# A change to a kernel

A Trainium2 kernel in Tile. Each change is traced through the code before it is run; then its result is given, and at the end why.

## The inputs

From the reference program:

~~~python
kernel_name = 'mk_adj_resnorm_d4_adj_128_351ec7'
~~~

The reference program's inputs, by name, type and shape:

~~~text
x: float32 [4096, 128]
adj: float32 [4096, 4096]
L0_gnn_W: float32 [128, 128]
L0_gnn_a: float32 [256, 1]
L1_gnn_W0: float32 [3, 128, 256]
L1_gnn_b0: float32 [256]
L1_gnn_W1: float32 [3, 256, 128]
L1_gnn_b1: float32 [128]
L2_gnn_weight: float32 [128, 128]
L2_gnn_att_src: float32 [1, 4, 32]
L2_gnn_att_dst: float32 [1, 4, 32]
L2_gnn_bias: float32 [128]
L3_gnn_W_self: float32 [128, 128]
L3_gnn_W_neigh: float32 [128, 128]
~~~

## The kernel

This version passes the check below. Parts that the changes do not touch are left out, as marked.

~~~python
from collections import deque
from contextlib import ExitStack
import numpy as np
import concourse.bass as bass
import concourse.tile as tile
from concourse import mybir
from concourse.masks import make_identity
from concourse._compat import with_exitstack
F32 = mybir.dt.float32
BF16 = mybir.dt.bfloat16
I32 = mybir.dt.int32
U16 = mybir.dt.uint16
# ... lines 13 to 17 left out
P = 128
IB = 512
TB = IB // P
# ... lines 21 to 26 left out
NEAR = 6
QT = 3
SLOTS = QT * P
MOST = 24
REST = MOST - NEAR
PAIRED = [0, 1, 2]
LAST = [0, 1]
# ... lines 34 to 37 left out
def adj_resnorm_d4(ctx: ExitStack, tc: tile.TileContext, x_in, xT_in, adj, adjT, pairs, diag_in, w0g, w0gT, a0, w1a, b1a,
                   w1b, b1b, w2, w2T, att_src, att_dst, b2, w3s, w3n, out):
    nc = tc.nc
    N, F = x_in.shape
    NT = N // P
# ... lines 43 to 49 left out
    state = ctx.enter_context(tc.tile_pool(name="state", bufs=1))
# ... lines 51 to 77 left out
    def later_inputs():
        for t, src in ((B1A, b1a), (B1B, b1b), (W2, w2), (ATS, att_src.rearrange("o h f -> (h f) o")),
                       (ATD, att_dst.rearrange("o h f -> (h f) o")), (B2R, b2.to_broadcast([P, F])), (W2S[:, 0:F], w2T),
                       (W3[:, 0, :], w3n), (W3[:, 1, :], w3s)):
            tc.keep_in_program_order(nc.sync.dma_start(t, src))
    def later_constants(psum, name):
        with tc.tile_pool(name="setup", bufs=1) as pool:
            att = pool.tile([P, 2, H], F32, name="att")
            nc.vector.memset(att, 0.0)
            for h in range(H):
                hp = slice(h * FO, (h + 1) * FO)
                for s, v in enumerate((ATS, ATD)):
                    tc.keep_in_program_order(nc.vector.tensor_copy(att[hp, s, h:h + 1], v[hp, :]))
# ... lines 91 to 96 left out
            rows = pool.tile([96, H], F32, name="rows")
            nc.vector.tensor_reduce(rows, ident[0:96, :].rearrange("p (q c) -> p c q", q=4)[:, 0:H, 0:3], AX.X, ALU.add)
            nc.vector.tensor_copy(selD, rows[:, :, None].to_broadcast([96, H, P]))
            tc.keep_in_program_order(nc.vector.tensor_tensor(W3[:, 1, :], W3[:, 1, :], ident, ALU.add))
# ... lines 101 to 112 left out
    def chunk(pool, src, ib, c, name="chunk", pinned=False):
        t = pool.tile([P, TB, IB], F32, name=name)
        r = nc.sync.dma_start(t, src[ib, c])
        if pinned:
            tc.keep_in_program_order(r)
# ... lines 118 to 233 left out
    def layer0(ld, ps_acc, ps_tr, ps_mm):
        with tc.tile_pool(name="l0", bufs=1) as l0, tc.tile_pool(name="l0w", bufs=2) as l0w, \
                tc.tile_pool(name="l0k", bufs=3) as l0k, \
                tc.tile_pool(name="ps_den", bufs=2, space=PSUM) as ps_den:
# ... lines 238 to 261 left out
            def masks(a, pinned=False):
                pos = l0w.tile([P, TB, IB], BF16, name="pos", bufs=5)
                r = nc.vector.tensor_scalar(pos, a, 0.0, None, op0=ALU.is_gt)
                if pinned:
                    tc.keep_in_program_order(r)
# ... lines 267 to 296 left out
            takes = deque()
            def first_list(i, a):
                top, at = firsts
                rows = a
                if i < NB - 1:
                    while takes:
                        takes.popleft()()
                    rows = x[:, i % 2 * (NT // 2):(i % 2 + 1) * (NT // 2), :].rearrange("p (k t) f -> p k (t f)", k=TB)
                    nc.scalar.copy(rows, a)
                def take(k):
                    row = rows[:, k, :]
# ... lines 308 to 311 left out
                    nc.vector.max_index(at[:, k, i, :], top[:, k, i, :], row)
                for k in range(TB):
                    takes.append(lambda k=k: take(k))
                if i == NB - 1:
                    while takes:
                        takes.popleft()()
# ... lines 318 to 321 left out
            def in_order(r):
                if ordered:
                    if ordered[-1] is not None:
# ... lines 325 to 360 left out
            def scores(i, pe):
# ... lines 362 to 364 left out
                sums = columns(parts)
                nc.vector.tensor_copy(e[:, tb], sums[:, :, 0])
                nc.vector.tensor_copy(den[:, tb], sums[:, :, 1])
                nc.vector.tensor_copy(degrees[0][:, tb], sums[:, :, 2])
# ... lines 369 to 376 left out
            for i in range(2):
# ... lines 378 to 380 left out
                known = []
                for n, j in enumerate(order):
# ... lines 383 to 398 left out
                    elif takes and i and n > 1:
                        takes.popleft()()
# ... lines 401 to 403 left out
                    if j <= i and p is None and n > 0:
                        p = ps_acc.tile([P, IB], F32, name="pacc")
                    if j < i:
                        known.append((j, a))
                    while n > 0 and known:
                        j, a = known.pop(0)
# ... lines 410 to 414 left out
            def sums_of(i, j, pe, first, last, pool=ld, name="chunk"):
# ... lines 416 to 421 left out
                elif takes:
                    takes.popleft()()
# ... lines 424 to 427 left out
            for i in range(2, NB):
# ... lines 429 to 437 left out
                def sums(group, first=False):
                    got = []
                    for n, j in enumerate(group):
# ... lines 441 to 444 left out
                        else:
                            got.append(sums_of(i, j, pe, first and n == 0, j == i and i in (2, NB - 1)))
                        if i == 2 and first:
                            keep_busy(lambda k: got[-1][2][:, k, :], TB)
                    if first and len(waiting) == 2:
                        keep(*waiting[1], rest[2], True)
                    return got
                def products(got, before=0):
                    for n, (j, a, _) in enumerate(got):
# ... lines 454 to 461 left out
                products(sums(groups[0], True), 1)
                second = sums(groups[1])
# ... lines 464 to 469 left out
                for n, group in enumerate(groups[2:], 3):
                    got = sums(group)
                    products(got)
                    if n == len(groups):
                        above_product(*owed[-1], kept[owed[-1]])
                        rest = (i, p, pe, got[-1][1], got[-1][2])
# ... lines 476 to 478 left out
                if i == 7:
                    tc.keep_in_program_order(nc.sync.dma_start(x, x_in.rearrange("(t p) f -> p t f", p=P)))
# ... lines 481 to 484 left out
            def finish(i):
                tb = slice(i * TB, (i + 1) * TB)
                nc.vector.tensor_add(den[:, tb], columns(edges[:, i * IB:(i + 1) * IB])[:, :, 1], den[:, tb])
                z = small.tile([P, TB], F32, name="z")
                nc.vector.tensor_scalar_max(z, den[:, tb], 1e-27)
                nc.vector.reciprocal(z, z)
                nc.vector.scalar_tensor_tensor(z, den[:, tb], 0.0, z, op0=ALU.is_gt, op1=ALU.mult)
                q = transpose4(ps_tr, "ptr", lambda k: numT[:, (i * TB + k) * P:(i * TB + k + 1) * P], in_order)
                for k in range(TB):
                    t = i * TB + k
                    nc.vector.scalar_tensor_tensor(x[:, t, :], q[:, k, :], z[:, k:k + 1], x[:, t, :],
                                                   op0=ALU.mult, op1=ALU.add)
                    stats(x[:, t, :], t)
            again = [(i, j) for i in range(NB - 3) for j in range(i + 3, NB)]
            finished, todo, ends = [], [], []
            rows = {}
            def step(after=0):
                if len(ends) > after:
                    i = ends.pop(0)
                    if i is not None:
                        normalize_x(i, ps_tr, "ptr", in_order)
                if todo:
                    finished.append(todo.pop(0))
                    finish(finished[-1])
# ... lines 509 to 511 left out
            for g in range(0, len(again), 2):
                got = []
                for i, j in again[g:g + 2]:
                    a = chunk(ld, adjT, i, j)
                    if j == i + 3:
                        rows[i] = (ps_mm.tile([P, IB], F32, name="pmm") if i == 1 else ps_den.tile([P, IB], F32, name="pden")), None
                    edge_sums(rows[i][0], masks(a), j, xp, j == i + 3, j == NB - 1)
                    got.append((i, j, a))
# ... lines 520 to 524 left out
                for n, (i, j, a) in enumerate(got):
# ... lines 526 to 528 left out
                    if j == i + 3:
                        rows[i] = rows[i][0], ps_acc.tile([P, IB], F32, name="pacc")
                    product(rows[i][1], j, a, j == i + 3, j == NB - 1)
                    if j == 3:
                        scores(NB - 1, rest[2])
                    if j == NB - 1:
                        add(i, rows[i][1], rows[i][0])
# ... lines 536 to 544 left out
            while todo or ends:
# ... lines 546 to 560 left out
    def network(usual):
        with ExitStack() as whole:
            enter = lambda **kw: whole.enter_context(tc.tile_pool(reuse_waits="tile", **kw))
            with ExitStack() as first, ExitStack() as l1h_pool:
                ps_acc, ps_tr, ps_mm = [first.enter_context(tc.tile_pool(name=n, bufs=2, space=PSUM, reuse_waits="tile"))
# ... lines 566 to 619 left out
                pairs = {c: lists.pairs(c) for c in PAIRED} if usual else {}
                def fetch(c, n):
                    for _ in range(n):
                        next(pairs[c], None)
                made = lists.build(0) if usual else None
                done = []
                def beside_first(ib, n, c, a):
                    if 0 < c < FAR[0] or ib in LAST and c in FAR:
                        lists.take(ib, c, a)
                    if (len(done), n) in ((1, 0), (1, 4), (2, 0)):
                        next(made)
                    if len(done) > 2 and n == 3:
                        tc.keep_in_program_order(lists.pause(t1[:, done[-1] * TB, 0:1]))
                        fetch(0, TB * 9 // 4)
                for ib, blk, p in propagate(lambda jt: x[:, jt, :], finished, seen=beside_first, blocks=[2, 3, 0, 4, 5, 1, 6, 7]):
# ... lines 635 to 637 left out
                    done.append(ib)
                    if usual:
                        lists.store(2, ib, t1)
                v = state.tile([P, NT, F], F32, name="v")
                def t2_of(t2T, p, cols):
                    return nc.vector.scalar_tensor_tensor(t2T, p, 2.0, xT[:, cols], op0=ALU.mult, op1=ALU.subtract)
                def second_end(ib, t2T):
                    blk = slice(ib * IB, (ib + 1) * IB)
                    for hh in range(HH):
                        ph = ps_mm.tile([P, IB], F32, name="pmm")
                        for k, r in enumerate((xT[:, blk], t1T[:, blk], t2T)):
                            nc.tensor.matmul(ph, W1A[:, k, hh * P:(hh + 1) * P], r, start=k == 0, stop=k == 2)
                        elu(hT[:, hh, blk], ph, B1A[:, hh:hh + 1], B1N[:, hh:hh + 1])
                    q = ps_tr.tile([P, TB, F], F32, name="ptr")
                    for k in range(TB):
                        for hh in range(HH):
# ... lines 654 to 661 stand in the diff
                    t2T = l1w.tile([P, IB], F32, name="t2T")
                    r = t2_of(t2T, p, blk)
                    if usual:
                        lists.chained(r)
                    second_end(ib, t2T)
                t1_pool.close()
                w = state.tile([P, NT, F], F32, name="w", tag="yn")
# ... lines 669 to 675 stand in the diff
                def times_w1(p, ib):
                    for hh in range(HH):
                        nc.tensor.matmul(p, W1B[:, HH + hh, :], hT[:, hh, ib * IB:(ib + 1) * IB], start=False, stop=False)
                for ib, blk, p in propagate(lambda jt: v[:, jt, :], beside=times_w1, seen=third, blocks=[b for b in range(NB) if not usual or b not in PAIRED]):
                    lvT = l1w.tile([P, IB], F32, name="t2T")
                    nc.scalar.copy(lvT, p)
                    q = transpose4(ps_tr, "ptr", lambda k: lvT[:, k * P:(k + 1) * P])
# ... lines 683 to 688 stand in the diff
                        nc.tensor.matmul(ph, wd[:, hh, :], hT[:, hh, blk], start=hh == 0, stop=hh == HH - 1)
                    nc.scalar.copy(h0T[:, blk], ph)
            if usual:
                sparse_layers(enter, lists, w, h0T)
                return
            factors = enter(name="factors", bufs=1)
            rdeg = factors.tile([P, NT], F32, name="rdeg")
            es = factors.tile([P, NT, H], F32, name="es")
            cs = factors.tile([P, NT, H], F32, name="cs")
            deg = factors.tile([P, NT, NW + 1], F32, name="deg")
            ps_nd = enter(name="ps_nd", bufs=1, space=PSUM)
            ps_a = [enter(name="ps_a", bufs=1, space=PSUM)]
            ps_p = enter(name="ps_p", bufs=1, space=PSUM)
# ... lines 702 to 707 left out
            def block_end(ib, p):
# ... lines 709 to 743 left out
                for half in range(2):
# ... lines 745 to 755 left out
                    for pn, at in zip(pns, range(half + 1 - len(pns), half + 1)):
                        two = slice(ib * TB + 2 * at, ib * TB + 2 * at + 2)
                        nc.scalar.activation(cs[:, two, :], pn[:, :, F:F + H], AF.Exp, scale=0.2)
                        nc.scalar.activation(es[:, two, :], pn[:, :, F:F + H], AF.Exp, scale=0.8)
                        for k in range(2):
                            t = ib * TB + 2 * at + k
# ... lines 762 to 784 left out
            class Pass:
                def __init__(self, blocks, heads):
# ... lines 787 to 790 left out
                    self.D, self.made = None, 0
                    self.sums = ps_nd
# ... lines 793 to 813 left out
                def targets(self, parts=range(4)):
                    if self.D is None:
                        self.D = l2w.tile([P, 4, IB], F32, name="D", bufs=2)
                    size = 2 if self is passes[2] else 1
                    for some in (parts[i:i + size] for i in range(0, len(parts), size)):
                        ds = []
                        for q, (pool, name) in zip(some, ((ps_x, "px"), (ps_p, "pp"))):
# ... lines 821 to 824 left out
                        for q, d in zip(some, ds):
                            nc.scalar.copy(self.D[:, q, :], d)
                            self.made += 1
                def step(self, nt, a, ap):
                    assert self.made == 4
# ... lines 830 to 837 left out
                    if self.wide:
                        t, t2 = flat(tau), flat(tau2)
                        only = self is passes[1] and layer1_done
# ... lines 841 to 850 left out
                def product(self, is_den, nt, r):
                    if nt == 0 and is_den:
                        self.den = self.sums.tile([P, IB], F32, name="den")
                    elif nt == 0:
                        self.num = self.sums.tile([P, IB], F32, name="num")
                    acc = self.den if is_den else self.num
                    for q, (head, _) in enumerate(self.parts):
                        nc.tensor.matmul(acc[32 * q:32 * q + 32, :], weights(nt, head, is_den), r[:, q, :],
                                         start=nt == 0, stop=nt == NT - 1)
                    if nt == NT - 1:
                        if is_den:
                            self.nd = (acc3[:, 0:WB].rearrange("p (q i) -> p q i", q=2) if self is passes[1]
                                       else l2w.tile([P, 2, IB], F32, name="nd"))
                        nc.scalar.copy(self.nd[:, int(is_den), :], acc)
                def finish(self):
                    more = (ps_p, "pp") if self in passes[0:2] else (ps_nd, "den") if self is passes[-1] else None
                    turn = lambda pool, name, i: transpose4(pool, name, lambda k: self.nd[:, i, k * P:(k + 1) * P])
                    if self in passes[2:-1]:
                        yield
                    q = turn(ps_x, "px", 1)
                    if more:
                        qn = turn(*more, 0)
                    yield
                    rd = small.tile([P, TB, 4], F32, name="rd")
                    nc.vector.reciprocal(rd, q.rearrange("p k (g f) -> p k g f", f=FO)[:, :, :, 0])
                    if not more:
                        qn = turn(ps_x, "px", 0)
                        yield
                    z = l2w.tile([P, TB, 4, FO], F32, name="z")
                    nc.vector.tensor_mul(z.rearrange("p k q f -> p (k q) f"), qn.rearrange("p k (g f) -> p (k g) f", f=FO),
                                         rd.rearrange("p k g -> p (k g)")[:, :, None].to_broadcast([P, TB * 4, FO]))
                    n, f = len(self.blocks), slice(self.heads[0] * FO, (self.heads[-1] + 1) * FO)
                    for i, b in enumerate(self.blocks):
                        xb = x[:, b * TB:(b + 1) * TB, f].rearrange("p k (h f) -> p k h f", f=FO)
                        eng = nc.vector if self is passes[-1] else nc.gpsimd
                        eng.tensor_tensor(xb, z.rearrange("p k (h b) f -> p k h b f", b=n)[:, :, :, i, :], xb, ALU.add)
                    yield
# ... lines 888 to 923 left out
            def layer3_product(blocks):
                first, last = blocks[0] == 0, blocks[-1] == NB - 1
                done = None
                for ib in range(NB):
                    parts = 2 if last and ib == NB - 1 else 1
                    n = IB // parts
                    for lo in range(0, IB, n):
# ... lines 931 to 933 left out
                        for c in blocks:
                            if lo == 0:
                                a = chunk(ld, adjT, ib, c)
                            for k in range(TB):
# ... lines 938 to 940 left out
                                if done and k == 1:
                                    layer3_out(done)
                                    done = None
# ... lines 944 to 948 left out
                        if last:
                            done = range((ib * IB + lo) // P, (ib * IB + lo + n) // P)
                        yield True
                if done:
                    layer3_out(done)
# ... lines 954 to 976 left out
            with tc.manual_schedule(engines={mybir.EngineType.PE, mybir.EngineType.DVE, mybir.EngineType.Activation,
                                             mybir.EngineType.Pool}):
                chains = deque()
                pieces = deque()
                behind = deque()
# ... lines 982 to 985 left out
                passes[0].sums = ps_first
                todo = deque((p, nt) for nt in range(NT) for p in passes[0:2])
                todo += [(p, nt) for p in passes[2:] for nt in range(NT)]
                ahead = None
                def one(queue):
                    while queue:
                        r = next(queue[0], None)
                        if r is not None or queue[0].gi_frame is not None:
                            return r
                        queue.popleft()
# ... lines 996 to 1000 left out
                def load():
                    nonlocal ahead
                    if todo and todo[0][0] is not passes[1]:
                        ahead = todo[0][0].load(todo[0][1])
                def step():
                    this, nt = todo.popleft()
# ... lines 1007 to 1009 left out
                    if nt == NT - 1 and this is passes[0]:
                        chains.append(passes[2].targets())
                def num(this, nt, tau2):
                    this.product(False, nt, tau2)
                    if nt == NT - 1 and this is not passes[-1]:
                        if this is passes[0]:
                            first_sums.close()
                            ps_a.append(enter(name="ps_a2", bufs=1, space=PSUM))
                        chains.append(this.finish())
                        if this.heads[-1] == H - 1:
                            chains.append(layer3_blocks(this.blocks))
                            chains.append(start_product(this.blocks))
                            if this is passes[1]:
# ... lines 1023 to 1026 left out
                def products():
                    if len(behind) > 2:
                        this, nt, _, tau2 = behind.popleft()
                        num(this, nt, tau2)
                    this, nt, tau, tau2 = behind.popleft()
                    this.product(True, nt, tau)
                    num(this, nt, tau2)
                    this, nt, tau, _ = behind[0]
                    this.product(True, nt, tau)
                for ib in range(NB):
# ... lines 1037 to 1039 left out
                    for first, last in zip(cuts, cuts[1:]):
# ... lines 1041 to 1052 left out
                        if last == NB:
                            end = block_end(ib, p)
                            next(end)
# ... lines 1056 to 1064 left out
                credit = 0.0
                wait = False
                while todo:
# ... lines 1068 to 1073 left out
                    if todo[0] == (passes[1], NT - 1):
                        while passes[2].made < 4:
# ... lines 1076 to 1088 left out
                    credit = min(credit + (2.0 if todo and todo[0][0].wide else 3.4), 6.0) if pieces else 0.0
                    while credit >= 1.0 and pieces and not wait:
                        credit -= 1.0
                        wait = one(pieces)
                this, nt, _, tau2 = behind.popleft()
# ... lines 1094 to 1097 left out
                for chain in (this.finish(), layer3_blocks(this.blocks)):
                    for _ in chain:
                        one(pieces)
                while pieces:
                    one(pieces)
            for _ in layer3_product(this.blocks):
# ... lines 1104 to 1108 left out
            call = getattr(self.engine, name)
            return lambda *a, **kw: self.pin(call(*a, **kw))
    class Lists:
        def __init__(self, whole, first, layer, own_entries):
            enter = lambda **kw: whole.enter_context(tc.tile_pool(reuse_waits="tile", **kw))
            self.keep = keep = enter(name="lists", bufs=1)
            self.psum = first.enter_context(tc.tile_pool(name="ps_u", bufs=2, space=PSUM, reuse_waits="tile"))
            dram = enter(name="dram", bufs=1, space=bass.MemoryType.DRAM)
            self.table = dram.tile([N + 1, F + H], F32, name="table")
            self.table_early = dram.tile([N + 1, F + H], F32, name="table_early")
            self.tables = [dram.tile([N + 1, F], F32, name=f"rows{n}") for n in range(3)]
            self.spread = dram.tile([NB, P, TB * SLOTS], BF16, name="spread")
            self.top = state.tile([P, NT, NB, 8], F32, name="top", tag="dv")
# ... lines 1122 to 1127 stand in the diff
            self.where = keep.tile([P, NT, QT], I32, name="where")
            units = len(PAIRED) * TB
            self.back = keep.tile([P, units, NEAR + QT], F32, name="back")
            self.into = keep.tile([P, units, QT], F32, name="into_column")
            self.column = keep.tile([P, TB], I32, name="column")
            self.tile_column = keep.tile([P, TB, QT], I32, name="tile_column")
            self.bad = keep.tile([P, 4, NB], F32, name="bad")
            self.iota = keep.tile([P, P], F32, name="iota")
            self.slot = keep.tile([P, SLOTS], F16, name="slot")
            self.place = keep.tile([P, TB, QT], F32, name="place")
            self.first = keep.tile([P, NB, 8], F32, name="first")
            self.own = keep.tile([P, 1], F32, name="own")
            self.below = keep.tile([P, P], BF16, name="below")
            self.row = keep.tile([P, TB, QT], I32, name="row")
            flat = lambda t: t.rearrange("p s r -> p (s r)") if len(t.shape) > 2 else t
            with tc.tile_pool(name="lists_i", bufs=1) as pool:
# ... lines 1144 to 1161 left out
                for rows in self.tables:
                    nc.scalar.dma_start(rows[N:N + 1, :], zero)
# ... lines 1164 to 1168 left out
            self.work = layer.enter_context(tc.tile_pool(name="lists_w", bufs=1, reuse_waits="tile"))
            self.both_at = self.work.tile([P, units, NEAR + QT], I32, name="both_at")
            self.both = self.work.tile([P, units, NEAR + QT, 2], F32, name="both_ways")
        def chained(self, r):
            if self.last is not None:
# ... lines 1174 to 1177 left out
        def take(self, ib, c, a, pinned=False):
            pin = self.chained if pinned else lambda r: r
            for k in range(TB):
# ... lines 1181 to 1188 left out
                pin(nc.vector.max_index(self.at[:, t - TB, ib, :], self.top[:, t, ib, :], row))
# ... lines 1190 to 1193 left out
        def build(self, c, pinned=False):
            pin = tc.keep_in_program_order if pinned else lambda r: r
# ... lines 1196 to 1198 left out
            top, found_at = (self.top[:, ts], self.at[:, (c - 1) * TB:c * TB]) if c else firsts
            flat = lambda t: t.rearrange("p k s r -> p (k s r)")
            rows = lambda t: t.rearrange("p k s r -> p k (s r)")
# ... lines 1202 to 1209 left out
            vector.tensor_reduce(deg, rows(there), AX.X, ALU.add)
# ... lines 1211 to 1214 left out
            vector.tensor_tensor(rows(key), rows(key), self.first.rearrange("p s r -> p (s r)")[:, None, :].to_broadcast([P, TB, NB * 8]), ALU.add)
            vector.tensor_mul(flat(key), flat(key), flat(there))
            pairs = top.rearrange("p k s r -> p (k s) r")
            vector.tensor_reduce(self.bad[:, 0, c:c + 1], pairs[:, :, 7], AX.X, ALU.max)
            vector.tensor_tensor(twice, pairs[:, :, 0:7], pairs[:, :, 1:8], ALU.is_equal)
            vector.tensor_mul(twice, twice, pairs[:, :, 1:8])
            vector.tensor_reduce(self.bad[:, 1, c:c + 1], twice, AX.XY, ALU.max)
            for k in range(TB):
                row, left = rows(key)[:, k], rows(there)[:, k]
# ... lines 1224 to 1241 left out
            at = work.tile([P, TB, SLOTS], BF16, name="spread")
            for k in range(TB):
                vector.tensor_scalar(at[:, k], self.slot, base[:, k:k + 1], None, op0=ALU.is_ge)
                vector.scalar_tensor_tensor(at[:, k], self.slot, end[:, k:k + 1], at[:, k], op0=ALU.is_lt, op1=ALU.mult)
            nc.scalar.dma_start(self.spread[c], at.rearrange("p k s -> p (k s)"))
            vector.tensor_reduce(self.bad[:, 3, c:c + 1], end, AX.X, ALU.max)
            for k in range(TB if c not in PAIRED else 0):
                same = work.tile([P, NEAR, NB * 8], F32, name="same", bufs=1)
                vector.tensor_tensor(same, best[:, k, 0:NEAR][:, :, None].to_broadcast([P, NEAR, NB * 8]),
                                        rows(key)[:, k][:, None, :].to_broadcast([P, NEAR, NB * 8]), ALU.is_equal)
                vector.tensor_tensor(same, same, rows(top)[:, k][:, None, :].to_broadcast([P, NEAR, NB * 8]), ALU.mult)
# ... lines 1253 to 1256 left out
            for k in range(TB):
                for j in range(QT):
                    pin(nc.tensor.matmul(u[:, k, j, :], at[:, k, j * P:(j + 1) * P], rec[:, k, :], start=True, stop=True))
# ... lines 1260 to 1274 left out
            if c in PAIRED:
                n = PAIRED.index(c)
                us = slice(n * TB, (n + 1) * TB)
                at = self.both_at[:, us]
                vector.tensor_copy(one(self.into[:, us]), u[:, :, 2 * REST])
                vector.tensor_scalar(at, self.source[:, ts], N - 1, 9, op0=ALU.bitwise_and, op1=ALU.logical_shift_left)
# ... lines 1281 to 1283 left out
                vector.tensor_tensor(at[:, :, 0:QT], at[:, :, 0:QT], own, ALU.bitwise_or)
                vector.tensor_tensor(at[:, :, QT:], at[:, :, QT:], self.column[:, :, None].to_broadcast([P, TB, NEAR]), ALU.bitwise_or)
                vector.tensor_scalar(at, at, n << 21, None, op0=ALU.bitwise_or)
                yield
                return
            where = self.where[:, ts]
            high = work.tile([P, TB, QT], I32, name="high", bufs=1)
            source = work.tile([P, TB, QT], I32, name="from", bufs=1)
            vector.tensor_copy(source, self.source[:, ts, 0:QT])
            vector.tensor_copy(one(where), u[:, :, 2 * REST])
            vector.tensor_scalar(where, where, 11, c << 18, op0=ALU.logical_shift_left, op1=ALU.bitwise_or)
            vector.tensor_scalar(high, source, 7 << 9, 12, op0=ALU.bitwise_and, op1=ALU.logical_shift_left)
            vector.tensor_tensor(where, where, high, ALU.bitwise_or)
            vector.tensor_scalar(high, source, IB - 1, None, op0=ALU.bitwise_and)
            vector.tensor_tensor(where, where, high, ALU.bitwise_or)
            vector.tensor_tensor(where, where, self.row, ALU.bitwise_or)
# ... lines 1300 to 1306 stand in the diff
                for j in range(QT):
                    yield self.by_index(self.value[:, t, j:j + 1], flat, self.where[:, t, j:j + 1])
        def pairs(self, c):
            flat = pairs.rearrange("c s i e -> (c s i) e")
            n = PAIRED.index(c)
            for u in range(n * TB, (n + 1) * TB):
                for j in range(NEAR + QT):
                    yield self.by_index(self.both[:, u, j, :], flat, self.both_at[:, u, j:j + 1])
        def paired(self, c):
            n = PAIRED.index(c)
            us, ts = slice(n * TB, (n + 1) * TB), slice(c * TB, (c + 1) * TB)
            key = self.work.tile([P, TB, NEAR + QT], F32, name="number")
            pin = self.chained
            pin(nc.vector.tensor_copy(key, self.source[:, ts]))
            pin(nc.vector.tensor_copy(self.value[:, ts], self.both[:, us, :, 0]))
            pin(nc.vector.scalar_tensor_tensor(self.back[:, us], key, float(N), self.both[:, us, :, 1], op0=ALU.is_lt, op1=ALU.mult))
        def rows_of(self, u, out, n):
            t = tile_of(u)
            for j in range(NEAR + QT):
                yield self.by_index(out[:, j, 0:F], self.tables[n], self.source[:, t, j:j + 1])
        def weigh(self, u, own, got, here, hot, pinned=False):
# ... lines 1328 to 1333 left out
            for j in range(QT, QT + NEAR):
                pin(nc.vector.scalar_tensor_tensor(here, got[:, j, 0:F], self.back[:, u, j:j + 1], here, op0=ALU.mult, op1=ALU.add))
        def store(self, n, ib, v):
            nc.scalar.dma_start(self.tables[n][ib * IB:(ib + 1) * IB, :].rearrange("(k p) f -> p k f", p=P), v[:, ib * TB:(ib + 1) * TB, :])
        def pause(self, behind=None):
            of = self.idle[:, 0:1] if behind is None else behind
            return nc.gpsimd.tensor_tensor(self.idle[:, 0:1], of, self.idle[:, 1:2], ALU.mult)
        def check(self, psum, name):
# ... lines 1342 to 1347 left out
            units = len(PAIRED) * TB
            free = self.into.rearrange("p u j -> p (u j)")
            left, own = free[:, 0:units], free[:, units:2 * units]
            nc.vector.tensor_scalar(self.back, self.back, 0.0, None, op0=ALU.is_gt)
            nc.vector.tensor_reduce(left, self.back, AX.X, ALU.add)
            for n, c in enumerate(PAIRED):
# ... lines 1354 to 1369 left out
    def tile_of(u):
        return PAIRED[u // TB] * TB + u % TB
    def second_product(lists, pool, pairs, t1, t1T, xT, hT, v, done, t2_of, second_end):
        units = len(LAST) * TB
        E = NEAR + QT
        late = slice(5 * IB, 8 * IB)
        soon = slice(2 * IB, 5 * IB)
        places = [t[:, cols].rearrange("p (j f) -> p j f", f=F)
                  for t, cols in ((hT[:, 0], late), (hT[:, 1], late), (t1T, soon), (xT, soon))]
        got = places[0:2] * 2 + places[2:4] * 2
        made, sums = {}, {}
        plan = {}
        def at(h, f, *args):
            plan.setdefault(h, []).append(lambda: f(*args))
# ... lines 1384 to 1392 stand in the diff
        def product(u):
            t, k = tile_of(u), u % TB
            if k == 0:
                sums[0] = pool.tile([P, IB], F32, name="t2T")
            p = lists.psum.tile([P, P], F32, name="u")
            nc.tensor.matmul(p, made.pop(u), ident, start=True, stop=False)
# ... lines 1399 to 1422 stand in the diff
            hooks[0] += 1
            if c in FAR:
# ... lines 1425 to 1442 stand in the diff
            made[u] = here, hot
        def product(u):
            t = tile_of(u)
            here, hot = made.pop(u)
            g = got.pop(u)
            p = ps_tr.tile([P, F], F32, name="ptr")
            for j in range(QT):
                nc.tensor.matmul(p, hot[:, j, :], g[:, j, :], start=j == 0, stop=False)
# ... lines 1451 to 1457 stand in the diff
                lists.store(1, c, w)
                ph = ps_mm.tile([P, IB], F32, name="pmm")
                for hh in range(hT.shape[1]):
                    nc.tensor.matmul(ph, wd[:, hh, :], hT[:, hh, blk], start=hh == 0, stop=hh == hT.shape[1] - 1)
                nc.scalar.copy(h0T[:, blk], ph)
        def builds():
            for c in (3, 4, 5, 6, 7):
# ... lines 1465 to 1477 stand in the diff
            hooks[0] += 1
            if h < 5 or h % 2:
# ... lines 1480 to 1485 stand in the diff
    def sparse_layers(enter, lists, w, h0T):
        psum, ps_p, ps_x = [enter(name=n, bufs=b, space=PSUM) for n, b in (("ps_u", 2), ("ps_p", 4), ("ps_x", 2))]
        l2 = enter(name="l2", bufs=2)
        spread, table = lists.spread, lists.table
        lists.psum = psum
        E = NEAR + QT
        W = 3 * H + 1
        ld = ld_of[0]
        rows = state.tile([P, NT, F + H], F32, name="rows", tag="v")
        own = l2.tile([P, NT, F + H], F32, name="own", bufs=1)
        dst = l2.tile([P, NT, W], BF16, name="dst", bufs=1)
        near = l2.tile([P, NT, H], F32, name="near", bufs=1)
# ... lines 1498 to 1505 left out
        fresh = None
        stored = set()
        packed = state.tile([P, EARLY - 2, QT, F + H], F32, name="packed", tag="dv")
        def early():
            for t in range(EARLY):
                if t < 2:
                    got[t] = l2.tile([P, E, F + H], F32, name="got", bufs=4)
                for j in range(QT):
                    lists.by_index(got[t][:, j, :] if t < 2 else packed[:, t - 2, j, :], lists.table_early, lists.source[:, t, j:j + 1])
        def block_end(ib, p):
# ... lines 1516 to 1527 left out
            nonlocal fresh
            fresh = oT[:, 0:1]
# ... lines 1530 to 1544 left out
            for half in range(2):
# ... lines 1546 to 1553 left out
                nc.vector.tensor_tensor(rows[:, two, :], pn[:, :, 0:F + H], scale.to_broadcast([P, 2, F + H]), ALU.mult)
                nc.vector.tensor_tensor(near[:, two, :], pn[:, :, F + H:F + 2 * H], scale.to_broadcast([P, 2, H]), ALU.mult)
                fresh = rows[:, two.start, 0:1]
            for of in (lists.table_early, table) if ib < NB - 1 else (table,):
                nc.scalar.dma_start(of[ib * IB:(ib + 1) * IB, :].rearrange("(k p) f -> p k f", p=P), rows[:, tb, :])
# ... lines 1559 to 1561 left out
            nc.vector.tensor_tensor(e, near[:, tb, :], rows[:, tb, F:F + H], ALU.add)
# ... lines 1563 to 1574 left out
            nc.vector.tensor_tensor(heads(own[:, tb, 0:F]), heads(rows[:, tb, 0:F]), e[:, :, :, None].to_broadcast([P, TB, H, FO]), ALU.mult)
# ... lines 1576 to 1581 left out
        got, told, wide = {}, {}, {}
        def gathers(t, behind={}):
            if t >= NT:
                return
            if t not in got:
                got[t] = l2.tile([P, E, F + H], F32, name="got", bufs=4)
            if 2 <= t < EARLY:
                nc.scalar.copy(got[t][:, 0:QT, :], packed[:, t - 2])
            for j in range(QT if t < EARLY else 0, E):
                nc.gpsimd.indirect_dma_start(got[t][:, j, :], None, table,
                                             bass.IndirectOffsetOnAxis(ap=lists.source[:, t, j:j + 1], axis=0))
                if j % 2:
                    lists.pause(behind.get(j))
# ... lines 1595 to 1598 left out
        def targets(t):
            if t < NT:
                at = wide[t // TB][:, t % TB]
                told[t] = psum.tile([P, QT * W + E * H + F + H], F32, name="u")
                for j in range(QT):
                    nc.tensor.matmul(told[t][:, j * W:(j + 1) * W], at[:, j * P:(j + 1) * P], dst[:, t], start=True, stop=True)
        def edges(t):
            g, u = got.pop(t), told.pop(t)
            d = u[:, 0:QT * W].rearrange("p (j s) -> p j s", s=W)
            wt = u[:, QT * W:QT * W + E * H].rearrange("p (j h) -> p j h", h=H)
            a = lists.value[:, t][:, :, None].to_broadcast([P, E, H])
            gw = l2.tile([P, E + 1, F + H], F32, name="gw")
            nc.scalar.copy(gw[:, E, :], own[:, t, :])
# ... lines 1612 to 1614 left out
            e = l2.tile([P, E, H], F32, name="score")
# ... lines 1616 to 1620 left out
            nc.vector.tensor_tensor(gw[:, 0:E, F:F + H], e, a, ALU.mult)
            nc.vector.tensor_tensor(wt, gw[:, 0:E, F:F + H], a, ALU.mult)
            nc.vector.tensor_tensor(heads(gw[:, 0:E, 0:F]), heads(g[:, :, 0:F]), wt[:, :, :, None].to_broadcast([P, E, H, FO]), ALU.mult)
            here = l2.tile([P, F + H], F32, name="here")
            nc.vector.tensor_reduce(here, gw[:, QT:, :].rearrange("p j f -> p f j"), AX.X, ALU.add)
            return u[:, QT * W + E * H:], into, gw, here
        def sums(so, into, gw, here):
# ... lines 1628 to 1668 left out
        adds = deque()
        ahead = {}
        def columns(t0, n, ib, queue=nc.sync):
# ... lines 1672 to 1674 left out
            queue.dma_start(a, src)
            return a
        def layer3_product(t0, n):
            for ib in range(NB):
                if ib % (TB // n) == 0:
                    a = ahead.pop((t0, ib), None)
                    if a is None:
# ... lines 1682 to 1688 left out
        def add_up():
            while adds:
                t0, p, blk = adds.popleft()
# ... lines 1692 to 1697 left out
        def layer3_end(t0, n, ib, a):
# ... lines 1699 to 1701 left out
            for k in range(TB):
                at = slice(ib * IB + k * P, ib * IB + (k + 1) * P)
                nc.tensor.matmul(p[:, k, :], acc3[:, at], ident, start=True, stop=False)
# ... lines 1705 to 1731 left out
        with tc.manual_schedule(engines={mybir.EngineType.PE, mybir.EngineType.DVE, mybir.EngineType.Activation,
                                         mybir.EngineType.Pool}):
            chains, pieces = deque(), deque()
            def one(queue, n=1):
                while queue and n:
                    r = next(queue[0], queue)
                    if r is not queue:
                        n -= 1
                    else:
                        queue.popleft()
            def multiply(n):
                for _ in range(n):
# ... lines 1744 to 1748 left out
            others = deque()
            pulled, weighed, apart = {}, {}, {}
            def pull():
                for u in range(len(LAST) * TB):
                    pulled[u] = l2.tile([P, E, F + H], F32, name="got", bufs=4)
                    yield from lists.rows_of(u, pulled[u], 1)
                for c in (5, 6, 7):
                    yield from lists.values(c)
# ... lines 1757 to 1761 left out
            def product(u):
                c, k = PAIRED[u // TB], u % TB
                if k == 0:
                    apart[c] = ps_p.tile([P, IB], F32, name="pp")
                p = apart[c][:, k * P:(k + 1) * P]
                here, into = weighed.pop(u)
                g = pulled.pop(u)
                nc.tensor.matmul(p, here[:, 0:F], ident, start=True, stop=False)
                for j in range(QT):
                    nc.tensor.matmul(p, g[:, j, 0:F], into[:, j, :], start=False, stop=j == QT - 1)
                if k == TB - 1:
                    end = block_end(c, apart.pop(c))
                    next(end)
                    others.append(end)
            plan = {}
# ... lines 1777 to 1782 stand in the diff
            order = [0, 1, 3, 4, 5, 6, 2, 7]
            hook = 0
            for ib in range(NB):
                if ib in LAST:
                    continue
                p = ps_p.tile([P, IB], F32, name="pp")
                for n, c in enumerate(order):
                    a = chunk(ld, adjT, ib, c)
                    for k in range(TB):
                        nc.tensor.matmul(p, w[:, c * TB + k, :], a[:, k, :], start=n == 0 and k == 0,
                                         stop=n == NB - 1 and k == TB - 1)
                        if k == 1:
                            one(others)
                    for _ in range(2 if ib == NB - 1 else 1):
                        one(chains)
                    for f in plan.pop(hook, ()):
                        f()
                    if known is not None:
                        lists.pause(known)
                    for _ in range(3):
                        next(pulls, None)
                    known = fresh
                    hook += 1
                end = block_end(ib, p)
                next(end)
                chains.append(end)
            assert not plan and not others
            while NB - 2 not in stored:
                one(chains)
            deque(pulls, 0)
            early()
            while chains:
# ... lines 1815 to 1824 left out
            for t in range(NT):
# ... lines 1826 to 1832 left out
                made = edges(t)
# ... lines 1834 to 1837 left out
                so = sums(*made)
# ... lines 1839 to 1843 left out
                for _ in range(3):
# ... lines 1845 to 1847 left out
                if summed is not None:
                    behind[5] = summed
                gathers(t + 2, behind)
            while chains or pieces:
# ... lines 1852 to 1855 left out
            ends = deque()
            late = [columns(NT - 1, 1, ib) for ib in range(0, NB, TB)]
            for ib in range(NB + 1):
                if ib < NB:
                    ends.append(layer3_end(NT - 1, 1, ib, late[ib // TB][:, ib % TB]))
                    next(ends[-1])
                if ib:
                    next(ends.popleft(), None)
                if ib < NB:
                    next(ends[-1])
# ... lines 1866 to 1868 left out
def kernel(x, adj, L0_gnn_W, L0_gnn_a, L1_gnn_W0, L1_gnn_b0, L1_gnn_W1, L1_gnn_b1, L2_gnn_weight,
           L2_gnn_att_src, L2_gnn_att_dst, L2_gnn_bias, L3_gnn_W_self, L3_gnn_W_neigh):
    import concourse.bacc as bacc
    from concourse.bass_utils import run_bass_kernel_spmd
    x, adj = np.asarray(x), np.asarray(adj)
    def blocks(v, rows, cols):
        return v.reshape(v.shape[0] // rows, rows // P, P, v.shape[1] // cols, cols).transpose(3, 0, 2, 1, 4)
    column_blocks = lambda v: np.asarray(v).reshape(-1, P).T
    host = {
        "x": x, "xT": x.T, "adj": blocks(adj, 2 * P, 2 * IB), "adjT": blocks(adj.T, IB, IB),
        "pairs": np.stack([np.stack([adj[:, c * IB:(c + 1) * IB], adj[c * IB:(c + 1) * IB].T], axis=-1) for c in PAIRED]),
# ... lines 1880 to 1887 left out
    for name, value in host.items():
        v = np.ascontiguousarray(value)
        arrays[f"in_{name}"] = v
        args.append(nc.dram_tensor(f"in_{name}", v.shape, mybir.dt.from_np(v.dtype), kind="ExternalInput").ap())
    args.append(nc.dram_tensor("out_0", x.shape, mybir.dt.from_np(x.dtype), kind="ExternalOutput").ap())
# ... lines 1893 to 1896 left out
~~~

## The check

Each version is built for the chip and then run in the instruction-level simulator with its race detector on. The run must end, and the outputs must be finite and agree with the reference within bounds. A version can fail by a data race, a semaphore race, a deadlock, NaN or inf, wrong values, a read of memory that it has not written, or a refusal by the build. The simulator fills memory that was never written with NaN and refuses most reads of bytes that still belong to an earlier tile. Tile gives a tile its slot at its first write; tiles of one tag take their slots in the order in which the code first writes them, while other ready work may be reordered; a deadlock over slots is found when the kernel is built. The race detector takes semaphore waits and drains, with what follows from them, as order. Queue order serves between TensorE's matmuls and transposes, except in the row-tile case below; on another engine it does not order a compute instruction's write after an earlier compute instruction's read, whatever the distance. It also counts as data races, when nothing orders them, two engines on one PSUM bank and 32-partition quadrant, reads included; two matmuls from different row tiles of one tiling mode into one bank and quadrant; and two Pool instructions in which different Q7 cores both read or both write the same 16 partitions, the cores being counted from each operand's start partition. A wait on an engine's compute instruction covers its earlier compute instructions. Most reads of SBUF or PSUM bytes last written under another tensor's name are refused, padding included.

## Change 1, to the kernel above

~~~diff
--- before.py
+++ after.py
@@ -654,8 +654,8 @@
                             nc.tensor.matmul(q[:, k, :], hT[:, hh, (ib * TB + k) * P:(ib * TB + k + 1) * P],
                                              w2x[:, hh, :], start=hh == 0, stop=hh == HH - 1)
                     nc.scalar.copy(v[:, ib * TB:(ib + 1) * TB, :], q)
-                    done[-1] = ib
                     if usual:
+                        lists.fresh = v[:, ib * TB, 0:1]
                         lists.store(0, ib, v)
                 second = second_product(lists, l1w, pairs, t1, t1T, xT, hT, v, done, t2_of, second_end) if usual else None
                 for ib, blk, p in propagate(lambda jt: t1[:, jt, :], order=[0, 4, 1, 5, 2, 6, 3, 7], seen=second, blocks=[b for b in range(NB) if not usual or b not in LAST]):
@@ -669,7 +669,7 @@
                 h0T = xT
                 third = None
                 if usual:
-                    fetch(PAIRED[-1], TB * 9)
+                    lists.finish()
                     lists.paired(PAIRED[-1])
                     l1s = l1h_pool.enter_context(tc.tile_pool(name="l1s", bufs=2, reuse_waits="tile"))
                     third = third_product(lists, l1s, ps_tr, ps_mm, v, w, hT, W1B, wd, h0T)
@@ -683,6 +683,7 @@
                     r = nc.vector.tensor_copy(w[:, ib * TB:(ib + 1) * TB, :], q)
                     if usual:
                         lists.chained(r)
+                        lists.fresh = w[:, ib * TB, 0:1]
                         lists.store(1, ib, w)
                     ph = ps_mm.tile([P, IB], F32, name="pmm")
                     for hh in range(HH):
@@ -1122,6 +1123,8 @@
             self.at = keep.tile([P, NT - TB, NB, 8], U16, name="at")
             self.diag = own_entries
             self.last = None
+            self.fresh = None
+            self.queue, self.credit = deque(), 0.0
             nc.scalar.dma_start(self.diag, diag_in)
             self.source = keep.tile([P, NT, NEAR + QT], I32, name="source")
             self.value = keep.tile([P, NT, NEAR + QT], F32, name="value")
@@ -1300,7 +1303,21 @@
             yield
         def by_index(self, out, of, index):
             tc.keep_in_program_order(nc.gpsimd.indirect_dma_start(out, None, of, bass.IndirectOffsetOnAxis(ap=index, axis=0)))
-            tc.keep_in_program_order(self.pause())
+            tc.keep_in_program_order(self.pause(self.fresh))
+        def ask(self, hook, rows):
+            self.queue.append((hook, rows))
+            return rows
+        def feed(self, hook, rate):
+            self.credit += rate
+            while self.credit >= 1 and self.queue and self.queue[0][0] <= hook:
+                if next(self.queue[0][1], self) is self:
+                    self.queue.popleft()
+                else:
+                    self.credit -= 1
+            self.credit = min(self.credit, rate)
+        def finish(self, rows=None):
+            while self.queue and any(rows is None or r is rows for _, r in self.queue):
+                deque(self.queue.popleft()[1], 0)
         def values(self, c):
             flat = adjT.rearrange("a b p k i -> (a b p k i)")[:, None]
             for t in range(c * TB, (c + 1) * TB):
@@ -1384,9 +1401,15 @@
         def fetch(c, n):
             for _ in range(n):
                 next(pairs[c], None)
-        def pull(u):
-            deque(lists.rows_of(u, got[u], 2), 0)
+        rows = [lists.rows_of(u, got[u], 2) for u in range(units)]
+        def some(c, n):
+            for _ in range(n):
+                r = next(pairs[c], None)
+                if r is None:
+                    return
+                yield r
         def weigh(u):
+            lists.finish(rows[u])
             here = pool.tile([P, F], F32, name="here2", bufs=1)
             lists.weigh(u, t1[:, tile_of(u), :], got[u], here, got[u][:, E:E + QT, :], True)
             made[u] = here
@@ -1399,24 +1422,27 @@
             for j in range(QT):
                 nc.tensor.matmul(p, got[u][:, j, :], got[u][:, E + j, :], start=False, stop=j == QT - 1)
             t2_of(sums[0][:, k * P:(k + 1) * P], p, slice(t * P, (t + 1) * P))
+            lists.fresh = sums[0][:, k * P:k * P + 1]
             if k == TB - 1:
                 second_end(PAIRED[u // TB], sums.pop(0))
         for c, h in ((1, 0), (2, 14)):
             build = lists.build(c, True)
             for n in range(3):
                 at(h + 3 * n, next, build)
-        at(0, pull, 0)
-        at(0, pull, 1)
-        at(7, fetch, 1, TB * E)
+        def known(c):
+            lists.finish(asked[c])
+            lists.paired(c)
+        asked = {}
+        for h, what in ((2, 0), (2, 1), (7, (1, TB * E)), (12, 2), (14, 3), (25, 4), (25, 5), (26, (2, 12)), (35, 6), (37, 7), (45, (2, TB * E))):
+            if isinstance(what, int):
+                lists.ask(h, rows[what])
+            else:
+                asked[what[0]] = lists.ask(h, some(*what))
         at(8, lists.paired, 0)
-        at(26, lists.paired, 1)
+        at(26, known, 1)
         for u, h in enumerate((9, 11, 27, 30, 33, 35, 41, 44)):
             at(h, weigh, u)
             at(h + 1, product, u)
-        for u, h in ((2, 12), (3, 13), (4, 25), (5, 25), (6, 35), (7, 37)):
-            at(h, pull, u)
-        at(26, fetch, 2, 12)
-        at(45, fetch, 2, TB * E)
         hooks = [0]
         def seen(ib, n, c, a):
             h = hooks[0]
@@ -1425,18 +1451,22 @@
                 lists.take(ib, c, a, True)
             for f in plan.pop(h, ()):
                 f()
+            lists.feed(h, 3.4)
             if h == 47:
                 assert not plan and not made and not sums
         return seen
     def third_product(lists, pool, ps_tr, ps_mm, v, w, hT, W1B, wd, h0T):
         units = len(PAIRED) * TB
         E = NEAR + QT
-        got, made = {}, {}
+        got, made, asked = {}, {}, {}
         def pull(u):
+            def rows():
+                got[u] = pool.tile([P, E, F], F32, name="got3", bufs=3)
+                yield from lists.rows_of(u, got[u], 0)
             if u < units:
-                got[u] = pool.tile([P, E, F], F32, name="got3", bufs=3)
-                deque(lists.rows_of(u, got[u], 0), 0)
+                asked[u] = lists.ask(3, rows())
         def weigh(u):
+            lists.finish(asked[u])
             here = pool.tile([P, F], F32, name="here3")
             hot = pool.tile([P, QT, P], F32, name="hot3")
             lists.weigh(u, v[:, tile_of(u), :], got[u], here, hot, True)
@@ -1451,7 +1481,8 @@
             for hh in range(hT.shape[1]):
                 nc.tensor.matmul(p, hT[:, hh, t * P:(t + 1) * P], W1B[:, hT.shape[1] + hh, :], start=False, stop=hh == hT.shape[1] - 1)
             nc.vector.tensor_tensor(w[:, t, :], p, here, ALU.add)
-            pull(u + 2)
+            lists.fresh = w[:, t, 0:1]
+            pull(u + 3)
             if u % TB == TB - 1:
                 c = PAIRED[u // TB]
                 blk = slice(c * IB, (c + 1) * IB)
@@ -1465,13 +1496,13 @@
                 for _ in lists.build(c, True):
                     yield
         build = builds()
-        pull(0)
-        pull(1)
+        for u in range(3):
+            pull(u)
         plan = {}
         for u, h in enumerate((6, 9, 11, 14, 16, 19, 22, 24, 27, 30, 32, 35)):
             plan.setdefault(h, []).append(lambda u=u: weigh(u))
             plan.setdefault(h + 1, []).append(lambda u=u: product(u))
-        plan[36].append(lambda: (deque(lists.values(3), 0), deque(lists.values(4), 0)))
+        plan[34] = [lambda: (lists.ask(34, lists.values(3)), lists.ask(34, lists.values(4)))]
         hooks = [0]
         def seen(ib, n, c, a):
             h = hooks[0]
@@ -1480,6 +1511,7 @@
                 next(build, None)
             for f in plan.pop(h, ()):
                 f()
+            lists.feed(h, 3.5)
             if h == 39:
                 assert not plan and next(build, None) is None
         return seen
@@ -1777,6 +1809,8 @@
             for u, h in enumerate((7, 10, 13, 16, 19, 22, 25, 28)):
                 plan.setdefault(h, []).append(lambda u=u: weigh(u))
                 plan.setdefault(h + 1, []).append(lambda u=u: product(u))
+            lists.finish()
+            lists.fresh = None
             pulls = pull()
             known = None
             load_spread(0)
~~~

### Trace

1. Hunks in order.
- 654: drops `done[-1] = ib`; `lists.fresh` names a column of `v`.
- 669: `fetch(PAIRED[-1], TB * 9)` becomes `lists.finish()`.
- 683: `lists.fresh` names a column of `w`.
- 1122: adds `fresh`, `queue`, `credit`.
- 1300: `by_index` pauses on `self.fresh`; adds `ask`, `feed`, `finish`.
- 1384: replaces `pull` with a `rows` list and adds the generator `some`; `weigh` first drains.
- 1399: `fresh` names a column of the open `t2T` tile; gathers become asked work, through `some` for `pairs`.
- 1425: feed of 3.4 per hook.
- The third_product hunks: lazy `got3` tiles, three ahead; `values(3)` and `values(4)` asked at hook 34; feed of 3.5.
- 1777: `lists.finish()` and `fresh = None`.

2. Is the new pause operand legal? `pause` runs `nc.gpsimd.tensor_tensor(self.idle[:, 0:1], of, self.idle[:, 1:2], ALU.mult)`. The operands `v`, `w` and `t2T` are F32 SBUF tiles with 128 partitions. The Trainium skill's GPSIMD page bars PSUM, which none of them is in, and core k keeps partitions 16k to 16k+15 for every operand here, since all of them start at partition 0. The shape is `[P, 1]`. Legal.

3. Are the bytes behind `fresh` written before they are read?
- Before hook 10, unless a block end has come, `fresh` is None and `idle` is read.
- The first block end, after hook 7, runs `nc.scalar.copy(v[...], q)` before naming `v`.
- `product(u)` names `sums[0][:, k * P:k * P + 1]` after `t2_of` has written those 128 columns.
- In the third pass, `nc.vector.tensor_tensor(w[:, t, :], p, here, ALU.add)` and the `tensor_copy` into `w` come before the naming.
Each source has its writer.

4. Can `fresh` hold a dead `t2T` tile and block its slot? For u=0 the tile opens at hook 10 and stays needed until u=3 at hook 31. At k=3 `second_end(PAIRED[u // TB], sums.pop(0))` follows the naming, and its tail sets `lists.fresh` to `v`. Block ends after hooks 15 and 23 do likewise. So no pause reads a `t2T` tile after that tile's own last use. For `v`, whose slot `rows` takes in sparse_layers, the third pass has already moved `fresh` to `w`. No slot cycle arises here.

5. Do `got3` slots with `bufs=3` lock? Units 0, 1, 2 are asked at the start. `product(u)` runs its matmuls on `got.pop(u)` and only then calls `pull(u + 3)`. The tile for u=3 is therefore created after the reads of u=0, and units 3 to 11 follow in turn. `weigh(u)` calls `lists.finish(asked[u])`, which drains the queue up to that generator, so `got[u]` exists. The ring holds.

6. Does `feed` count correctly? It runs `if next(self.queue[0][1], self) is self: self.queue.popleft()`, otherwise it takes one credit. The sentinel is the Lists object, so a generator that yields None is not mistaken for a finished one. `rows_of` yields what `by_index` gives; for unit 0, nine steps are spread over hooks 2, 3 and later at 3.4 a hook, and `weigh(0)` at hook 9 would drain any rest. This sentinel matters for the next question, because `some` uses a different one.

7. What does `some` see from `pairs[c]`? The lines are `r = next(pairs[c], None)`, `if r is None: return`, `yield r`. The generator does `yield self.by_index(self.both[:, u, j, :], flat, self.both_at[:, u, j:j + 1])`. The whole of `by_index` is printed: two `tc.keep_in_program_order(...)` statements, then `def ask`. There is no `return`, so its value is None and the generator yields None on every trip. The removed call pattern, `for _ in range(n): next(pairs[c], None)`, ignored the value, so None did no harm there. In `some` the first yielded None is read as exhaustion.

8. Run it for `asked[1] = some(1, TB * E)`, with TB=4 and E = 6+3 = 9, thus n=36.
- When the queue reaches this item, the first `next` on `some` calls `next(pairs[1], None)`, which issues one gather: u=4, j=0, into `both[:, 4, 0, :]`.
- r is None, so `some` returns without yielding.
- `feed` gets `self` back and pops the item. One gather of 36 was issued.
- At hook 26 `known(1)` calls `lists.finish(asked[1])`. Nothing is left, and draining could not have helped, since the generator has ended.
- Then `lists.paired(1)` runs.

9. What does `paired(1)` read? n=1, so `us = slice(4, 8)`. `nc.vector.tensor_copy(self.value[:, ts], self.both[:, us, :, 0])` reads 4 × 9 = 36 elements per partition. Only unit 4, j=0 was gathered. The next instruction reads `self.both[:, us, :, 1]` over the same units.

10. Does anything else write these bytes? `self.both` is a `bufs=1` tile of pool `lists_w`, declared with no memset after it before `def chained`. `fetch(0, TB * 9 // 4)` in `beside_first` advances only `pairs[0]`: five block turns of 9 give at least 36, so `paired(0)` is whole and its units 0 to 3 are complete. The indices `both_at` for c=1 are made by `lists.build(1, True)` at hooks 0, 3 and 6 of the second pass, so an earlier fetch would have had no indices. The `fetch` in second_product is still defined but no longer called in the printed plan. Lines 635 to 637 are left out, but lie in the first pass, before that build. So 35 entries of `both` per partition are unwritten at hook 26.

11. The other pair list: `some(2, 12)` and `some(2, TB * E)` issue one gather each, two of 36 for units 8 to 11. `lists.finish()` now stands where `fetch(PAIRED[-1], TB * 9)` stood, and the queue holds nothing for this list. `paired(2)` repeats the fault later.

12. How does it show? The space of `lists_w` has either never been written, so it holds NaN, or still carries bytes of an earlier layer's tile, whose read is refused. The pool's address is not printed. In either case the DVE copy in `paired(1)` reads bytes of `both` that no instruction wrote under that name. If the NaN were let through, it would travel by `back` into `weigh`.

13. Weighing: the slot and `fresh` questions closed. The pair lists fail on every schedule, since the missing gathers are never issued at all. The first meeting is `paired(1)` at hook 26 of the second pass. The forecast is a read of unwritten memory, with NaN on the way as the alternative reading.

Verdict before the run: it reads memory that it has not written, or goes out of bounds (chance of passing: 2 in 100).

### Result

The version read memory that it had not written, or went out of bounds.

~~~text
RuntimeError: Attempt to read data for sbuf tensor both_ways_2293 (id: 362) accessed memory that's potentially conflicting with
  - i_2259 (line 1147, id: 356)
~~~

## Trying a fix

Steps 7 to 9 found it: `both_ways_2293` is `self.both`, read by `paired(1)` after `some` took a yielded None for exhaustion; `i_2259` (line 1147) is the earlier owner of those bytes. `some` needs a sentinel that no gather yields; one place serves both lists.

~~~diff
--- before.py
+++ after.py
@@ -1405,6 +1405,6 @@
         def some(c, n):
             for _ in range(n):
-                r = next(pairs[c], None)
-                if r is None:
+                r = next(pairs[c], pairs)
+                if r is pairs:
                     return
                 yield r
~~~

With `pairs` as the sentinel, `some(1, 36)` issues all 36 gathers before `paired(1)`, and `some(2, 12)` plus the second request issue the 36 for c=2. The indices are built by hooks 6 and 20, before hooks 7 and 26. The queue grows longer, yet each `weigh` drains to its own rows and shared places are asked after their last product. A second fault around `fresh` or the `got3` tiles may still be hidden, but none shows in the printed code. Chance of passing: 80 in 100.

The patched version passed the check.

The run confirms that a sentinel other than None ends the fault. It proves no hunk of the change by itself, and the patched version was not run on a chip. The patch cures the fault: the missing gathers are now issued. It adds no wait of its own and gives up no part of the change, and since both pair lists pass through `some`, no second place needs mending.

## Why change 1 failed

The rule comes from the check: most reads of bytes that still belong to an earlier tile are refused. The reading instruction is not named; it is likely the copy into `value` in `paired(1)`. Before the change, `fetch` called `next(pairs[c], None)` and ignored the value, so a yielded None cost nothing.

A run on a chip would be harmed: without those gathers, `value` and `back` take stale bytes and the results are wrong (not run).

The trace in hindsight. Steps 7 and 8 decided it, and they hold. The counts hold when redone: TB * E = 36, one gather issued, 35 entries missing at hook 26, two of 36 for c=2, and nine gathers a turn for c=0, where four turns are enough. A detail of step 6 is false and decides nothing: it spreads unit 0's gathers over hooks 2, 3 and later, but the 3.4 credits carried from hook 1 let six go at hook 2, and the other three go at hook 3.

The result settles the doubt in step 12: the bytes were those of an earlier tile, `i`, rather than NaN in fresh memory. Step 12 speaks of an earlier layer's tile, and that detail does not fit either: with the lines that the change adds, line 1147 falls just after `with tc.tile_pool(name="lists_i", bufs=1) as pool:`, so `i` is most likely a setup tile of `Lists.__init__` itself. The exact reader stays likely only.

Step 10 marks lines left out of the first pass. The hooks at which steps 3 and 4 place the block ends rest on `propagate`, which is not printed.

To carry over. When a change wraps a generator and tests what it yields, check the yielded value itself: a function without a return gives None, so a None default cannot mark the end of a generator that may yield None, and the work silently stops at the first None.
